# A change to a kernel

A Trainium2 kernel in raw Bass. Each change is traced through the code before it is run; then its result is given, and at the end why.

## The inputs

The reference program's inputs, by name, type and shape:

~~~text
L0_attn_a_x: float32 [4, 512, 128]
L0_attn_a_W: float32 [400, 128]
L0_attn_b_Wi: float32 [128, 128]
L0_attn_b_Wf: float32 [128, 128]
L0_attn_b_Wg: float32 [128, 128]
L0_attn_b_conv_i: float32 [128, 4]
L0_attn_b_conv_f: float32 [128, 4]
L0_attn_b_g_norm_weight: float32 [128]
L0_attn_b_Wo: float32 [128, 128]
L0_ffn_gate_w: float32 [8, 128]
L0_ffn_expert_bias: float32 [8]
L0_ffn_w1: float32 [8, 128, 352]
L0_ffn_w2: float32 [8, 352, 128]
L0_ffn_w3: float32 [8, 128, 352]
~~~

## The kernel

This version passes the check below. Parts that the changes do not touch are left out, as marked.

~~~python
from contextlib import ExitStack
import concourse.bass as bass
from concourse import mybir
F32 = mybir.dt.float32
BF16 = mybir.dt.bfloat16
I32 = mybir.dt.int32
U32 = mybir.dt.uint32
ALU = mybir.AluOpType
ACT = mybir.ActivationFunctionType
AX = mybir.AxisListType
ADD, SUB, MUL = ALU.add, ALU.subtract, ALU.mult
P = 128
B, T, C = 4, 512, 128
NT = B * T // P
TB = T // P
H, HS = 16, 8
VW = HS + 1
GH = 4
NG = H // GH
GROUPS = B * NG
NE, HID = 8, 352
HC = [(0, 128), (128, 128), (256, 96)]
HP = P * len(HC)
TOPK = 2
HT = NT // 2
JOBS = 23
ALL = 4 * JOBS
ROWS, OUTS = 12, 8
LN_EPS = 1e-5
LOG_EPS = 1e-7
CONV_K = 4
NEG = -1e30
OFF = [(i, j) for i in range(1, TB) for j in range(i)]
PAIR = {ij: n for n, ij in enumerate(OFF + [(j, j) for j in range(TB)])}
NOFF = len(OFF)
UNITS = 10
PAIRS = UNITS // 2
def unit_plan():
    plan = []
    for r in range(0, GH, 2):
        plan += [("diag", r), ("far", r), ("diag", r + 1), ("far", r + 1), ("mid", r)]
    return plan
PLAN = unit_plan()
def block_at(r, i, j):
    if i == j:
        return PLAN.index(("diag", r)), P * j
    if j == 1:
        return PLAN.index(("mid", r - r % 2)), 256 * (r % 2) + P * (i - 2)
    u = PLAN.index(("far", r))
    return (u, P * (i - 1)) if j == 0 else (u, 384)
def build(nc, x, W, Wi, Wf, Wg, conv_i, conv_f, gnw, Wo, gate_w, ebias, w1, w2, w3, out):
    x_rows = x.rearrange("b (t p) c -> p (b t) c", p=P)
    out_rows = out.rearrange("b (t p) c -> p (b t) c", p=P)
    xs_d = [nc.dram_tensor(f"scaled_rows{m}", [HT * TOPK * P, C], F32, kind="Internal").ap() for m in range(4)]
    parts_d = nc.dram_tensor("parts", [2, 2, H, 5, HS, T], BF16, kind="Internal").ap()
    gates_d = nc.dram_tensor("gates", [2, 2, H, 3, T], BF16, kind="Internal").ap()
    yr_d = [nc.dram_tensor(f"token_out{m}", [(HT * TOPK + JOBS) * P, C], F32, kind="Internal").ap() for m in range(4)]
    with ExitStack() as ctx:
        def sb(name, shape, dt=F32):
            return ctx.enter_context(nc.sbuf_tensor(name, shape, dt))
        def sem(name):
            return ctx.enter_context(nc.semaphore(name))
        ps = ctx.enter_context(nc.psum_tensor("ps", [P, 8, 512], F32))
# ... lines 64 to 68 left out
        onesb = sb("onesb", [P, P], BF16)
# ... lines 70 to 74 left out
        zeros = sb("zeros", [P, C])
# ... lines 76 to 81 left out
        WT = sb("WT", [P, 3 * C + H])
        gwT = sb("gwT", [P, NE])
        xt = sb("xt", [P, NT, C])
        xh = sb("xh", [P, NT, C])
        xT = sb("xT", [P, NT * P])
# ... lines 87 to 105 left out
        own = {"dve": (nc.vector, s_dve), "act": (nc.scalar, s_act), "pool": (nc.gpsimd, s_pool)}
        def link(ins, who="dve"):
            count[who] += 1
            engine, done = own[who]
            ins.then_inc(done, 1)
            engine.wait_ge(done, count[who])
        def bc(ap, shape):
            return ap.to_broadcast(shape)
        NORMS = [(1, 0), (1, 1), (1, 2), (1, 3), (2, 0), (2, 1), (3, 0), (3, 1), (2, 2), (2, 3), (3, 2), (3, 3)]
        def norm_number(n, b):
            return b if n == 0 else B + NORMS.index((n, b))
        def batch(b):
            return slice(TB * b, TB * b + TB)
        def norm_stats_half(hf):
            v = nc.vector
            t = slice(HT * hf, HT * hf + HT)
            for i in range(HT * hf, HT * hf + HT):
                ins = v.bn_stats(st6[:, i, :], xt[:, i, :])
            link(ins)
            for i in range(HT * hf, HT * hf + HT):
                ins = v.bn_aggr(mv[:, i, :], st6[:, i, :])
            link(ins)
            v.tensor_scalar(lnv[:, t], mv[:, t, 1], LN_EPS, None, ADD).then_inc(s_var, 1)
        def norm_root_half(hf):
            g = nc.gpsimd
            t = slice(HT * hf, HT * hf + HT)
            g.wait_ge(s_var, hf + 1)
            g.tensor_tensor(lnr[:, t], lnv[:, t], mhalf[:, :], ALU.pow).then_inc(s_std, 1)
        def norm_apply_half(hf):
            v = nc.vector
            v.wait_ge(s_std, hf + 1)
            for i in range(HT * hf, HT * hf + HT):
                v.tensor_scalar(xh[:, i, :], xt[:, i, :], mv[:, i, 0:1], lnr[:, i:i + 1], SUB, MUL).then_inc(s_norm, 1)
        def norm_stats(n, b):
            v = nc.vector
# ... lines 141 to 153 left out
        def norm_root(n, b):
            g = nc.gpsimd
            g.wait_ge(s_var, 2 + NORMS.index((n, b)) + 1)
            g.tensor_tensor(lnr[:, batch(b)], lnv[:, batch(b)], mhalf[:, 0:TB], ALU.pow).then_inc(s_std, 1)
        def norm_apply(n, b):
            v = nc.vector
            v.wait_ge(s_xTp, norm_number(n - 1, b) + 1)
            v.wait_ge(s_std, 2 + NORMS.index((n, b)) + 1)
            for i in range(TB * b, TB * b + TB):
                v.tensor_scalar(xh[:, i, :], xt[:, i, :], mv[:, i, 0:1], lnr[:, i:i + 1], SUB, MUL).then_inc(s_norm, 1)
        def turn_tensor(n, b, bank):
            pe = nc.tensor
            pe.wait_ge(s_norm, TB * (norm_number(n, b) + 1))
            for k in range(TB):
                ins = pe.transpose(ps[:, bank, P * k:P * k + P], xh[:, TB * b + k, :], ident[:, :])
            ins.then_inc(s_xTp, 1)
        def turn_scalar(n, b, bank):
            a = nc.scalar
            a.wait_ge(s_xTp, norm_number(n, b) + 1)
            stored = {1: hf_of(b), 2: 1 + hf_of(b), 3: 1 + hf_of(b)}.get(n, 0)
            if stored:
                a.wait_ge(s_xs, 32 * stored)
            a.activation(xT[:, 512 * b:512 * b + 512], ps[:, bank, :], ACT.Copy).then_inc(s_xT, 1)
        def hf_of(b):
            return b // 2
        L8 = sb("L8", [P, HT, NE])
        V8 = sb("V8", [P, HT, NE])
# ... lines 181 to 204 left out
        idh = sb("idh", [P, JOBS])
        id_in = sb("id_in", [P, 2, JOBS], U32)
        id_out = sb("id_out", [P, 2, JOBS], U32)
        jobf = sb("jobf", [P, JOBS])
        job_expert = sb("job_expert", [P, 2, JOBS], I32)
        room = sb("room", [P, (2 * B + B) * T])
        qk = room[:, 0:2 * B * T].rearrange("p (n b t) -> p n b t", n=2, b=B)
        GT = room[0:H, 2 * B * T:3 * B * T].rearrange("p (b t) -> p b t", b=B)
        w13 = room[:, 0:NE * 2 * HID].rearrange("p (e m h) -> p e m h", e=NE, m=2)
        room2 = sb("room2", [P, 2 * 3 * T])
        part = room2[:, :].bitcast(BF16).rearrange("p (a n k t) -> p a n k t", a=2, n=2, k=3)
        rest = sb("rest", [P, 2, T])
        inlane = rest[:, :, :].rearrange("p n t -> p (n t)").bitcast(BF16).rearrange("p (r l) -> p r l", r=TOPK * HT)
        tiled = sb("tiled", [P, ROWS * C])
        rows = tiled[:, :].rearrange("p (n c) -> p n c", n=ROWS)
        gp = tiled[0:H, :].bitcast(BF16).rearrange("h (n k t) -> h n k t", n=2, k=3)
        w2s = room2[:, 0:NE * len(HC) * C].rearrange("p (e k c) -> p e k c", e=NE, k=len(HC))
        att = ctx.enter_context(ExitStack())
        def asb(name, shape, dt=F32):
            return att.enter_context(nc.sbuf_tensor(name, shape, dt))
        QS = asb("QS", [102, 2, 8, T], BF16)
        KS = asb("KS", [102, 2, 8, T], BF16)
        PP = asb("PP", [P, 2, UNITS, 512])
        mx = asb("mx", [P, B, 2])
        mxa = asb("mxa", [P, B, 2])
        fs = asb("fs", [P, B])
        feps = asb("feps", [P, B])
        va = asb("va", [P, NT, H, VW])
        z = asb("z", [P, NT, H])
        az = asb("az", [P, NT, H])
        lg = asb("lg", [P, NT, H])
        Gt = asb("Gt", [P, B, TB, H])
        Ct = asb("Ct", [P, B, TB, H])
        dec = asb("dec", [P, B, NOFF, H])
        rowf = asb("rowf", [P, B, TB, H])
        gr = rest[0:H, 0, :]
        vp = asb("vp", [P, 2, NOFF, H, VW])
        A = asb("A", [P, 3, 1024])
        Wrows = A[:, 0, 0:3 * C].rearrange("p (n c) -> p n c", n=3)
        Wgr = A[0:H, 0, 3 * C:4 * C]
        gwr = A[0:NE, 0, 4 * C:5 * C]
        E = asb("E", [P, 4, 512])
        OT = asb("OT", [P, 7, P])
        tmp = asb("tmp", [P, 3, GH, VW])
        YS = asb("YS", [P, TB, H, VW])
        rn = asb("rn", [P, TB, H])
        s_wT = sem("s_wT")
        s_wTc = sem("s_wTc")
        s_qkp = sem("s_qkp")
        s_qk = sem("s_qk")
        s_vzp = sem("s_vzp")
        s_vz = sem("s_vz")
        s_l = sem("s_l")
        s_lg = sem("s_lg")
        s_gp = sem("s_gp")
        s_gt = sem("s_gt")
        s_dif = sem("s_dif")
        s_exp = sem("s_exp")
        s_gTp = sem("s_gTp")
        s_gT = sem("s_gT")
        s_mx = sem("s_mx")
        s_mxa = sem("s_mxa")
        s_fs = sem("s_fs")
        s_part = sem("s_part")
        s_gpart = sem("s_gpart")
        s_vp = sem("s_vp")
        s_store = sem("s_store")
        s_stack = [sem("s_stack0"), sem("s_stack1")]
        s_fill = sem("s_fill")
        s_zb = sem("s_zb")
        s_S = sem("s_S")
        s_A = sem("s_A")
        s_Q = sem("s_Q")
        s_D = sem("s_D")
        s_E = sem("s_E")
        s_PD = sem("s_PD")
        s_pv = sem("s_pv")
        s_Oo = sem("s_Oo")
        s_Od = sem("s_Od")
        s_OT = sem("s_OT")
        s_Y = sem("s_Y")
        s_xa = sem("s_xa")
        BK_S, BK_D, BK_OFF, BK_DIA, BK_T = 0, 4, 5, 6, 7
        NCONST = 17
        PARTS, GPARTS = 9, 5
        STACKS = 16 * 8
        STORES = 16 * 10
        def proj_sync():
            sp = nc.sync
            for b in range(B):
                sp.dma_start(xt[:, TB * b:TB * b + TB, :], x_rows[:, TB * b:TB * b + TB, :]).then_inc(s_x, 16)
            sp.dma_start(Wrows[:, :, :], W[0:3 * C, :].rearrange("(n p) c -> p n c", p=P)).then_inc(s_w, 16)
            sp.dma_start(Wgr[:, :], W[3 * C:3 * C + H, :]).then_inc(s_w, 16)
            sp.dma_start(gwr[:, :], gate_w).then_inc(s_w, 16)
            sp.dma_start(ebt[:, :], ebias.partition_broadcast(P)).then_inc(s_eb, 16)
        def fill_sync():
            sp = nc.sync
            sp.wait_ge(s_const, 4)
            for t in (QS, KS):
                rows96 = t[72:96].rearrange("p s h t -> p (s h t)").bitcast(F32).rearrange("p (n c) -> p n c", c=C)
                sp.dma_start(rows96, bc(zeros[0:24, :].unsqueeze(1), [24, rows96.shape[1], C])).then_inc(s_fill, 16)
                gates = t[96:102].rearrange("p s h (n c) -> p (s h n) c", c=P)
                sp.dma_start(gates, bc(onesb[0:6, :].unsqueeze(1), [6, gates.shape[1], P])).then_inc(s_fill, 16)
        def stack_sync(n):
            sp, b, half, slot = nc.sync, n // 2, n % 2, n % 2
            if half == 0:
                sp.wait_ge(s_part, PARTS * (b + 1))
                if b >= 2:
                    sp.wait_ge(s_stack[0], STACKS * (b - 1))
                    sp.wait_ge(s_stack[1], STACKS * (b - 1))
                for which, pieces in ((0, 3), (1, 5)):
                    for k in range(pieces):
                        sp.dma_start(parts_d[b % 2, which, :, k, :, :], part[:, b % 2, which, k % 3, :]).then_inc(s_store, 16)
                sp.wait_ge(s_gpart, GPARTS * (b + 1))
                for n2 in range(2):
                    sp.dma_start(gates_d[b % 2, n2], gp[:, n2, :, :]).then_inc(s_store, 16)
                sp.wait_ge(s_store, STORES * (b + 1))
            if n >= 2:
                sp.wait_ge(s_S, PAIRS * 2 * (n - 1))
            heads = slice(8 * half, 8 * half + 8)
            for k in range(3):
                sp.dma_start(QS[24 * k:24 * k + 24, slot, :, :],
                             parts_d[b % 2, 0, heads, 0:3, :, :].rearrange("h k d t -> (k d) h t")).then_inc(s_stack[slot], 16)
                sp.dma_start(KS[24 * k:24 * k + 24, slot, :, :],
                             parts_d[b % 2, 1, heads, k:k + 3, :, :].rearrange("h k d t -> (k d) h t")).then_inc(s_stack[slot], 16)
            if n >= 2:
                sp.wait_ge(s_D, 8 * (n - 1))
            sp.dma_start(QS[96:99, slot, :, :], gates_d[b % 2, 0, heads].rearrange("h k t -> k h t")).then_inc(s_stack[slot], 16)
            sp.dma_start(KS[99:102, slot, :, :], gates_d[b % 2, 1, heads].rearrange("h k t -> k h t")).then_inc(s_stack[slot], 16)
        def const_pool():
            g = nc.gpsimd
            def part1(t, v):
                link(g.memset(t[:], v), who="pool")
            def triangle(t, op, fill, base, pattern, cm):
                g.affine_select(out=t[:], in_=t[:], compare_op=op, fill=fill, base=base,
                                pattern=pattern, channel_multiplier=cm).then_inc(s_const, 1)
            part1(ident, 0.0)
            triangle(ident, ALU.not_equal, 1.0, 0, [[-1, P]], 1)
            part1(tri, 1.0)
            triangle(tri, ALU.is_ge, 0.0, 0, [[1, P]], -1)
            g.memset(zeros[:, :], 0.0).then_inc(s_const, 1)
            g.memset(onesb[:, :], 1.0).then_inc(s_const, 1)
            g.memset(ones[:, :], 1.0).then_inc(s_const, 1)
            g.memset(va[:, :, :, HS:VW], 1.0).then_inc(s_const, 1)
            link(g.memset(mhalf[:, :], -0.5), who="pool")
            norm_root_half(0)
            part1(identb, 0.0)
            triangle(identb, ALU.not_equal, 1.0, 0, [[-1, P]], 1)
            part1(negmask, 0.0)
            triangle(negmask, ALU.is_ge, NEG, 0, [[0, TB], [1, P]], -1)
            norm_root_half(1)
            bound_pool(0)
            part1(trib, 1.0)
            triangle(trib, ALU.is_ge, 0.0, -1, [[1, P]], -1)
            g.iota(iom8[:, :], [[1, NE]], base=-8, channel_multiplier=0, allow_small_or_imprecise_dtypes=True).then_inc(s_const, 1)
            g.iota(iojob[:, :], [[1, JOBS]], base=0, channel_multiplier=0, allow_small_or_imprecise_dtypes=True).then_inc(s_const, 1)
            g.iota(io128[:, :], [[P, HT]], base=0, channel_multiplier=0, allow_small_or_imprecise_dtypes=True).then_inc(s_const, 1)
            g.iota(iolane[:, :], [[1, P]], base=0, channel_multiplier=0, allow_small_or_imprecise_dtypes=True).then_inc(s_const, 1)
            g.iota(idhi[:, :], [[1, 1]], base=HT * TOPK, channel_multiplier=HT * TOPK, allow_small_or_imprecise_dtypes=True).then_inc(s_const, 1)
            g.iota(idpad[:, :], [[P, JOBS]], base=HT * TOPK * (P + 1), channel_multiplier=1, allow_small_or_imprecise_dtypes=True).then_inc(s_const, 1)
            g.iota(idlo[:, :, :], [[1, TOPK], [TOPK, HT]], base=0, channel_multiplier=0, allow_small_or_imprecise_dtypes=True).then_inc(s_const, 1)
            part1(carry1, 1.0)
            g.memset(carry1[:, :, 0:1], 0.0).then_inc(s_const, 1)
            for n in range(NOFF):
                decayed_pool(0, n)
            bound_pool(1)
        def bound_pool(hf):
            g = nc.gpsimd
            g.wait_ge(s_mx, 4 * (hf + 1))
            b2 = slice(2 * hf, 2 * hf + 2)
            g.partition_all_reduce(mxa[:, b2, :].rearrange("p b n -> p (b n)"), mx[:, b2, :].rearrange("p b n -> p (b n)"),
                                   P, bass.bass_isa.ReduceOp.max).then_inc(s_mxa, 1)
        def weights_tensor():
            pe = nc.tensor
            pe.wait_ge(s_const, 1)
            pe.wait_ge(s_w, 48)
            for n in range(3):
                pe.transpose(ps[:, 7, P * n:P * n + P], Wrows[:, n, :], ident[:, :])
            pe.transpose(ps[:, 7, 3 * P:3 * P + H], Wgr[:, :], ident[0:H, 0:H])
            pe.transpose(ps[:, 7, 3 * P + H:3 * P + H + NE], gwr[:, :], ident[0:NE, 0:NE]).then_inc(s_wT, 1)
        def proj_tensor(b):
# ... lines 386 to 392 left out
            for n in range(2):
                if b:
                    pe.wait_ge(s_qk, 2 * b - 1 + n)
                pe.matmul(ps[:, 2 + n, :], WT[:, C * n:C * n + C], xT[:, T * b:T * b + T],
                          start=True, stop=True).then_inc(s_qkp, 1)
            if b:
                pe.wait_ge(s_vz, 2 * b)
            for t in range(TB):
                i = TB * b + t
                ins = pe.matmul(ps[:, 4 + t // 2, 256 * (t % 2):256 * (t % 2) + C + H], xT[:, P * i:P * i + P],
                                WT[:, 2 * C:3 * C + H], start=True, stop=True)
            ins.then_inc(s_vzp, 1)
        def gates_tensor(hf):
            pe = nc.tensor
# ... lines 407 to 423 left out
        def proj_scalar(b):
            a = nc.scalar
            if b == 0:
                a.wait_ge(s_wT, 1)
                a.activation(WT[:, :], ps[:, 7, 0:3 * C + H], ACT.Copy).then_inc(s_wTc, 1)
                a.activation(gwT[:, :], ps[:, 7, 3 * C + H:3 * C + H + NE], ACT.Copy).then_inc(s_wTc, 1)
            turn_scalar(0, b, b % 2)
            for n in range(2):
                a.wait_ge(s_qkp, 2 * b + n + 1)
                a.activation(qk[:, n, b, :], ps[:, 2 + n, :], ACT.Copy).then_inc(s_qk, 1)
            a.wait_ge(s_vzp, b + 1)
            a.wait_ge(s_const, 6)
            for t in range(0, TB, 2):
# ... lines 437 to 441 left out
        def gates_scalar(hf):
            a = nc.scalar
            t = slice(HT * hf, HT * hf + HT)
            a.wait_ge(s_vz, 4 * (hf + 1))
            link(a.activation(az[:, t], z[:, t], ACT.Abs), who="act")
            link(a.activation(az[:, t], az[:, t], ACT.Exp, scale=-1.0), who="act")
            a.activation(az[:, t], az[:, t], ACT.Ln, bias=1.0).then_inc(s_l, 1)
        def decays_scalar(hf):
            a = nc.scalar
            b2 = slice(2 * hf, 2 * hf + 2)
            a.wait_ge(s_dif, hf + 1)
            a.activation(dec[:, b2], dec[:, b2], ACT.Exp).then_inc(s_exp, 1)
            a.activation(rowf[:, b2, 1:TB, :], rowf[:, b2, 1:TB, :], ACT.Exp).then_inc(s_exp, 1)
        def gates_vector(hf):
# ... lines 456 to 464 left out
            for i in range(2, TB):
                link(v.tensor_tensor(Ct[:, b2, i, :], Ct[:, b2, i - 1, :], whole[:, :, i - 1], ADD))
            v.tensor_tensor(Gt[:, b2, 1:TB, :], Ct[:, b2, 1:TB, :], own[:, :, 1:TB], ADD).then_inc(s_gt, 1)
            v.wait_ge(s_gt, hf + 1)
            n = 0
# ... lines 470 to 473 left out
        def gate_rows_vector(b):
            v = nc.vector
            v.wait_ge(s_gTp, b + 1)
            v.tensor_copy(GT[:, b, :], ps[0:H, 7, :]).then_inc(s_gT, 1)
        def bound_vector(hf):
            v = nc.vector
            for b in range(2 * hf, 2 * hf + 2):
                for n in range(2):
                    v.wait_ge(s_qk, 2 * b + n + 1)
                    v.tensor_reduce(mx[:, b, n:n + 1], qk[:, n, b, :], AX.X, ALU.max, apply_absolute_value=True).then_inc(s_mx, 1)
        def bound_scale_vector(hf):
            v = nc.vector
            b2 = slice(2 * hf, 2 * hf + 2)
            v.wait_ge(s_mxa, hf + 1)
            link(v.tensor_scalar(mxa[:, b2, :], mxa[:, b2, :], 1e-8, None, MUL))
            link(v.tensor_tensor(fs[:, b2], mxa[:, b2, 0], mxa[:, b2, 1], MUL))
            link(v.tensor_scalar(fs[:, b2], fs[:, b2], 1e-20, 1e30, ALU.max, ALU.min))
            link(v.reciprocal(fs[:, b2], fs[:, b2]))
            link(v.tensor_scalar(fs[:, b2], fs[:, b2], 1.25, 1.0, MUL, ALU.min))
            v.tensor_scalar(feps[:, b2], fs[:, b2], LOG_EPS, None, MUL).then_inc(s_fs, 1)
# ... lines 494 to 534 left out
        def decayed_pool(b, n):
            g = nc.gpsimd
            if n == 0:
                g.wait_ge(s_exp, 2 * (b // 2) + 2)
                g.wait_ge(s_vz, 2 * b + 2)
                if b >= 2:
                    g.wait_ge(s_pv, 2 * NG * (b - 1))
            j = OFF[n][1]
            g.tensor_tensor(vp[:, b % 2, n, :, :], va[:, TB * b + j, :, :],
                            bc(dec[:, b, n, :].unsqueeze(2), [P, H, VW]), MUL).then_inc(s_vp, 1)
        AT_OFF, AT_DIA = PAIRS + 3, PAIRS + 4
        AT_TAKE_OFF, AT_TAKE_DIA = PAIRS + 2, PAIRS + 3
        AT_TURN_OFF, AT_TURN_DIA = 2 * PAIRS + 1, 2 * PAIRS + 2
        LAST = PAIRS * (GROUPS + 1) + 4
        def at(U, offset, stage):
            G, n = divmod(U - offset, PAIRS)
            if 0 <= G < GROUPS and n == 0:
                stage(G)
        def heads_of(p):
            return [PLAN[u][1] for u in (2 * p, 2 * p + 1) if PLAN[u][0] == "diag"]
        def scores_tensor(G, p):
            pe = nc.tensor
            b, g = divmod(G, NG)
            n, half = 2 * b + g // 2, g % 2
            slot = n % 2
            U = PAIRS * G + p
            if p == 0 and half == 0:
                pe.wait_ge(s_stack[slot], STACKS * (b + 1))
            if U >= 2:
                pe.wait_ge(s_A, U - 1)
            for u in (2 * p, 2 * p + 1):
                kind, r = PLAN[u]
                bank = ps[:, BK_S + 2 * (U % 2) + u % 2, :]
                def block(col, width, r, j, t0):
                    h = 4 * half + r
                    return pe.matmul(bank[:, col:col + width], KS[0:96, slot, h, P * j:P * j + P],
                                     QS[0:96, slot, h, t0:t0 + width], start=True, stop=True)
                if kind == "diag":
                    for j in range(TB):
                        ins = block(P * j, P, r, j, P * j)
                elif kind == "far":
                    block(0, 384, r, 0, P)
                    ins = block(384, P, r, 2, 3 * P)
                else:
                    block(0, 256, r, 1, 2 * P)
                    ins = block(256, 256, r + 1, 1, 2 * P)
            ins.then_inc(s_S, 1)
            for r in heads_of(p):
                hh = GH * G + r
                if hh:
                    pe.wait_ge(s_E, hh)
                h = 4 * half + r
                dst = ps[:, BK_D, :]
                for j in range(TB):
                    pe.matmul(dst[:, P * j:P * j + P], KS[96:102, slot, h, P * j:P * j + P], QS[96:102, slot, h, P * j:P * j + P],
                              start=(j == 0), stop=False, skip_group_check=True)
                pe.matmul(dst, identb[:, :], negmask[:, :, :].rearrange("p j t -> p (j t)"), start=False, stop=True,
                          skip_group_check=True).then_inc(s_D, 1)
        def off_sums_tensor(G):
            pe = nc.tensor
            b, g = divmod(G, NG)
            pe.wait_ge(s_vp, NOFF * (b + 1))
            pe.wait_ge(s_Q, PAIRS * (G + 1))
            if G:
                pe.wait_ge(s_Y, 2 * G - 1)
            for n, (i, j) in enumerate(OFF):
                for r in range(GH):
                    u, col = block_at(r, i, j)
                    ins = pe.matmul(ps[32 * r:32 * r + VW, BK_OFF, P * i:P * i + P], vp[:, b % 2, n, GH * g + r, :],
                                    PP[:, G % 2, u, col:col + P], start=(n == 0), stop=False, skip_group_check=True)
            ins.then_inc(s_pv, 1)
        def diagonal_sums_tensor(G):
            pe = nc.tensor
            b, g = divmod(G, NG)
            pe.wait_ge(s_PD, GH * (G + 1))
            if G:
                pe.wait_ge(s_Y, 2 * G)
            for j in range(TB):
                for r in range(GH):
                    u, col = block_at(r, j, j)
                    ins = pe.matmul(ps[32 * r:32 * r + VW, BK_DIA, P * j:P * j + P], va[:, TB * b + j, GH * g + r, :],
                                    PP[:, G % 2, u, col:col + P], start=(j == 0), stop=False, skip_group_check=True)
            ins.then_inc(s_pv, 1)
        def turn_sums_tensor(G, part2):
            pe = nc.tensor
            pe.wait_ge(s_Od if part2 else s_Oo, G + 1)
            bank = BK_DIA if part2 else BK_OFF
            for k in range(4) if part2 else range(3):
                ins = pe.transpose(ps[:, bank, P * k:P * k + P], OT[:, (3 if part2 else 0) + k, :], ident[:, :])
            ins.then_inc(s_OT, 1)
        def heads_tensor():
# ... lines 626 to 628 left out
            pe.wait_ge(s_zb, 2)
            pe.wait_ge(s_fill, 64)
            pe.wait_ge(s_const, 8)
            for U in range(LAST):
# ... lines 633 to 662 left out
        def combine_vector(G, part2):
# ... lines 664 to 668 left out
            if not part2:
                v.tensor_tensor(tmp[:], turned[:, 0:3], bc(rowf[:, b, 1:TB, hs].unsqueeze(3), [P, 3, GH, VW]), MUL).then_inc(s_Y, 1)
                return
            v.wait_ge(s_Y, 2 * G + 1)
# ... lines 673 to 681 left out
        def square_scalar(G, p):
            a = nc.scalar
            U = PAIRS * G + p
            a.wait_ge(s_A, U + 1)
            if G >= 2 and p == 0:
                a.wait_ge(s_pv, 2 * (G - 1))
            a.activation(PP[:, G % 2, 2 * p:2 * p + 2, :].rearrange("p k t -> p (k t)"), A[:, U % 3, :], ACT.Square,
                         bias=feps[:, G // NG:G // NG + 1]).then_inc(s_Q, 1)
        def gate_scalar(G, r):
            a = nc.scalar
            hh = GH * G + r
            a.wait_ge(s_D, hh + 1)
            if hh >= 4:
                a.wait_ge(s_PD, hh - 3)
            a.activation(E[:, hh % 4, :], ps[:, BK_D, :], ACT.Exp).then_inc(s_E, 1)
        def take_sums_scalar(G, diagonal):
            a = nc.scalar
            a.wait_ge(s_pv, 2 * G + 1 + diagonal)
            if G:
                a.wait_ge(s_OT, 2 * G - 1 + diagonal)
            if diagonal:
                a.activation(OT[:, 3:7, :].rearrange("p k t -> p (k t)"), ps[:, BK_DIA, :], ACT.Copy).then_inc(s_Od, 1)
            else:
                a.activation(OT[:, 0:3, :].rearrange("p k t -> p (k t)"), ps[:, BK_OFF, P:512], ACT.Copy).then_inc(s_Oo, 1)
# ... lines 706 to 787 left out
        s_th = sem("s_th")
        s_si = sem("s_si")
        s_sg = sem("s_sg")
        s_u = sem("s_u")
        s_rec = sem("s_rec")
        s_og = sem("s_og")
        s_sq = sem("s_sq")
        s_ho = sem("s_ho")
        s_ms = sem("s_ms")
        s_rt = sem("s_rt")
        s_xr = sem("s_xr")
        BK_A, BK_B, BK_R, BK_Y, BK_F, BK_I, BK_X = 0, 1, 3, 4, 5, 6, 7
        TAIL = [81, 83, 85, 87]
        IN_HEADS = {'stats0': 28, 'apply0': 32, 'turn0': 34, 'stats1': 48, 'apply1': 51, 'turn1': 53, 'logits': 54,
                    'softmax': 55, 'exp': 56, 'top': 57, 'first': 58, 'second': 59, 'ranks': 60, 'weigh': 60, 'scale0': 61,
                    'scale1': 62, 'slots': 61, 'spread': 62, 'high': 62, 'lanes0': 63, 'lanes1': 63, 'number': 64, 'ids': 65, 'experts': 66, 'stats2': 68, 'apply2': 72, 'turn2': 74}
        ROOTS_IN_HEADS = {24: 0, 40: 1, 56: 2}
        IN_FIRST = {'stats': 4, 'apply': 5, 'turn': 6, 'logits': 7, 'softmax': 8, 'exp': 8, 'top': 9, 'first': 10, 'second': 11,
                    'ranks': 12, 'weigh': 12, 'scale': (12, 13), 'slots': 13, 'spread': 14, 'lanes': (15, 16), 'number': 17,
                    'ids': 17, 'experts': 18, 'taps': 19}
        IN_LATER = {'add x': (5, 6), 'stats x': (6, 7), 'apply x': (7, 8), 'turn x': (8, 9), 'project': (9, 10),
                    'sigmoids': (9, 10), 'recur': (9, 10), 'squares': (10, 11), 'finish': (10, 11), 'means': (10, 12), 'out': (11, 13),
                    'stats y': (12, 14), 'apply y': (13, 15), 'turn y': (14, 15),
                    'logits': 16, 'softmax': 17, 'exp': 17, 'top': 18, 'first': 18, 'second': 19, 'ranks': 19, 'weigh': 20,
                    'scale': (20, 21), 'slots': 20, 'spread': 21, 'lanes': (21, 22), 'number': 22, 'ids': 22, 'experts': 22}
        ADDS_IN_LAST = (6, 7)
        X_USES = [("turn", 1, 0), ("turn", 1, 1), ("logits", 0), ("ranks", 0), ("number", 0), ("turn", 1, 2), ("turn", 1, 3),
                  ("logits", 1), ("ranks", 1), ("number", 1)]
        for m in (1, 2):
            X_USES += [("turn", 2, 2 * m - 2), ("turn", 2, 2 * m - 1), ("means", 2 * m - 2), ("means", 2 * m - 1),
                       ("turn", 3, 2 * m - 2), ("turn", 3, 2 * m - 1), ("logits", m + 1), ("ranks", m + 1), ("number", m + 1)]
        def bank_x_tensor(*which):
            n = X_USES.index(which)
            if n == 0:
                return
            kind, k = X_USES[n - 1][0], X_USES[n - 1][-1]
            if kind == "turn":
                nc.tensor.wait_ge(s_xT, norm_number(*X_USES[n - 1][1:]) + 1)
            elif kind == "means":
                nc.tensor.wait_ge(s_ms, k + 1)
            else:
                nc.tensor.wait_ge({"logits": s_rd, "ranks": s_rk, "number": s_id}[kind], k + 1)
        def turn_x_tensor(n, b):
            bank_x_tensor("turn", n, b)
            turn_tensor(n, b, BK_X)
        def weights_sync():
            sp = nc.sync
            sp.wait_ge(s_part, PARTS * B)
            sp.wait_ge(s_gpart, GPARTS * B)
            sp.dma_start(w13[:, :, 0, 0:HID], w1.rearrange("e c h -> c e h")).then_inc(s_ww, 16)
            sp.dma_start(w13[:, :, 1, 0:HID], w3.rearrange("e c h -> c e h")).then_inc(s_ww, 16)
            sp.wait_ge(s_store, STORES * B)
            for k, (h0, hw) in enumerate(HC):
                sp.dma_start(w2s[0:hw, :, k, :], w2[:, h0:h0 + hw, :].rearrange("e p c -> p e c")).then_inc(s_ww, 16)
        def prepare_tensor(m, stage):
            pe = nc.tensor
            n, hf = 1 + 2 * (m // 2), m % 2
            if stage == "logits":
                pe.wait_ge(s_xT, norm_number(n, 2 * hf + 1) + 1)
                bank_x_tensor("logits", m)
                for i in range(HT):
                    ii = HT * hf + i
                    ins = pe.matmul(ps[:, BK_X, NE * i:NE * i + NE], xT[:, P * ii:P * ii + P], gwT[:, :], start=True, stop=True)
                ins.then_inc(s_lgp, 1)
            if stage == "ranks":
# ... lines 853 to 855 left out
                pe.matmul(ps[:, BK_X, 0:64], trib[:, :], flat, start=True, stop=True)
                pe.matmul(ps[:, BK_X, 64:128], onesb[:, :], flat, start=True, stop=True).then_inc(s_rank, 1)
            if stage == "number":
                bank_x_tensor("number", m)
# ... lines 860 to 866 left out
        def prepare_scalar(m, stage):
            a = nc.scalar
            if stage == "exp":
                a.wait_ge(s_rd, m + 1)
                a.activation(L8[:], L8[:], ACT.Exp).then_inc(s_re, 1)
            if stage == "high":
                a.wait_ge(s_eq, m + 1)
                a.activation(injobid[:, :, 0, :], injob[:], ACT.Copy, scale=idhi[:, 0:1]).then_inc(s_in, 1)
        def scale_scalar(m, part2):
            a = nc.scalar
            hf = m % 2
            a.wait_ge(s_wts, m + 1)
            for i in range(TB * part2, TB * part2 + TB):
                for k in range(TOPK):
                    ins = a.activation(xs[:, i, k, :], xh[:, HT * hf + i, :], ACT.Copy, scale=wts[:, k, i:i + 1])
            ins.then_inc(s_scaled, 1)
        def prepare_vector(m, stage):
            v = nc.vector
            hf = m % 2
            def e8(ap):
                return bc(ap.unsqueeze(2), [P, HT, NE])
            def both(ap):
                return bc(ap.unsqueeze(1), [P, TOPK, HT, NE])
            def iom():
                return bc(iom8[:, :].unsqueeze(1), [P, HT, NE])
# ... lines 892 to 936 left out
            if stage == "spread":
# ... lines 938 to 944 left out
                wide = [P, TOPK * HT, JOBS]
                v.tensor_tensor(injob[:], bc(iojob[:, :].unsqueeze(1), wide), bc(flat.unsqueeze(2), wide), ALU.is_equal).then_inc(s_eq, 1)
                v.wait_ge(s_eq, m + 1)
                v.tensor_tensor(injobid[:, :, 1, :], injob[:], bc(idlo[:].rearrange("p k t -> p (k t)").unsqueeze(2), wide), MUL).then_inc(s_in, 1)
            for k in range(TOPK):
                if stage != f"lanes{k}":
                    continue
                half = [P, HT, P]
                v.tensor_tensor(inlane[:, HT * k:HT * k + HT, :], bc(iolane[:, :].unsqueeze(1), half),
                                bc(lane[:, k, :].unsqueeze(2), half), ALU.is_equal).then_inc(s_lane, 1)
            if stage == "ids":
                v.wait_ge(s_idp, m + 1)
# ... lines 957 to 967 left out
        VECTOR_STAGES = ("softmax", "top", "first", "second", "weigh", "slots", "spread", "lanes0", "lanes1", "ids", "experts")
        def prepare_heads_tensor(U):
            for b in range(3):
                if U == IN_HEADS[f"turn{b}"]:
                    turn_x_tensor(1, b)
            for stage in ("logits", "ranks", "number"):
                if U == IN_HEADS[stage]:
                    prepare_tensor(0, stage)
        def prepare_heads_scalar(U, exp):
            if exp and U == IN_HEADS["exp"]:
                prepare_scalar(0, "exp")
            if exp and U == IN_HEADS["high"] + 1:
                prepare_scalar(0, "high")
            for k in range(2):
                if exp and U == IN_HEADS[f"scale{k}"]:
                    scale_scalar(0, k)
            for b in range(3):
                if not exp and U + 1 == IN_HEADS[f"turn{b}"]:
                    turn_scalar(1, b, BK_X)
        def prepare_heads_vector(U):
            for b in range(3):
                if U == IN_HEADS[f"stats{b}"]:
                    norm_stats(1, b)
                if U == IN_HEADS[f"apply{b}"]:
                    norm_apply(1, b)
            for stage in VECTOR_STAGES:
                if U == IN_HEADS[stage]:
                    prepare_vector(0, stage)
        def prepare_heads_pool(hh):
            if hh in ROOTS_IN_HEADS:
                norm_root(1, ROOTS_IN_HEADS[hh])
            if hh >= GROUPS * GH - ROWS + 1:
                gather_pool(hh - (GROUPS * GH - ROWS + 1))
        def scaled_sync(m):
            sp = nc.sync
            flat = xs_d[m].rearrange("(p i k) c -> p i k c", p=P, i=HT)
            for k in range(2):
                sp.wait_ge(s_scaled, 2 * m + k + 1)
                sp.dma_start(flat[:, TB * k:TB * k + TB], xs[:, TB * k:TB * k + TB]).then_inc(s_xs, 16)
        def gather_pool(J):
            g = nc.gpsimd
            m, s = divmod(J, JOBS)
            if s == 0:
                g.wait_ge(s_id, m + 1)
                g.wait_ge(s_xs, 32 * (m + 1))
            if J == 0:
                g.wait_ge(s_store, STORES * B)
            if J >= ROWS:
                g.wait_ge(s_tp, turns(J - ROWS))
            g.indirect_dma_start(rows[:, J % ROWS, :], None, xs_d[m],
                                 bass.IndirectOffsetOnAxis(ap=id_in[:, m % 2, s:s + 1], axis=0)).then_inc(s_row[J % ROWS], 16)
        def return_pool(J):
            g = nc.gpsimd
            m, s = divmod(J, JOBS)
            g.wait_ge(s_y, J + 1)
            g.indirect_dma_start(yr_d[m], bass.IndirectOffsetOnAxis(ap=id_out[:, m % 2, s:s + 1], axis=0),
                                 ysb[:, J % OUTS, :], None).then_inc(s_ret[J % OUTS], 16)
        def back_sync(layer, b):
            sp = nc.sync
            m, q = 2 * layer + b // 2, 4 * layer + b
            if b % 2 == 0:
                for k in range(OUTS):
                    sp.wait_ge(s_ret[k], 16 * len(range(k, JOBS * (m + 1), OUTS)))
            if q >= 2:
                sp.wait_ge(s_xm, q - 1)
            src = yr_d[m][0:HT * TOPK * P, :].rearrange("(p i k) c -> p i k c", p=P, i=HT)
            sp.dma_start(yb[:, b % 2], src[:, TB * (b % 2):TB * (b % 2) + TB]).then_inc(s_back[b % 2], 16)
        def add_vector(layer, b):
            v = nc.vector
            v.wait_ge(s_back[b % 2], 16 * (2 * layer + b // 2 + 1))
            y = yb[:, b % 2]
            link(v.tensor_tensor(y[:, :, 0, :], y[:, :, 0, :], y[:, :, 1, :], ADD))
            v.tensor_tensor(xt[:, batch(b), :], xt[:, batch(b), :], y[:, :, 0, :], ADD).then_inc(s_xm, 1)
        def steps(m, t):
            return (JOBS + 2) * m + t + 2
        def turns(J):
            m, s = divmod(J, JOBS)
            return steps(m, s - 1)
        def turn_tensor_step(m, t):
# ... lines 1047 to 1050 left out
            if 0 <= t - 1 < JOBS:
                J = JOBS * m + t - 1
# ... lines 1053 to 1055 left out
            if t + 1 < JOBS:
                J = JOBS * m + t + 1
# ... lines 1058 to 1060 left out
        def turn_scalar_step(m, t):
            a = nc.scalar
            n = steps(m, t)
            a.wait_ge(s_tp, n)
            if 0 <= t - 1:
                a.wait_ge(s_AB, 2 * (JOBS * m + min(t, JOBS)))
            if 0 <= t - 3:
                a.wait_ge(s_yp, JOBS * m + t - 2)
            c0, c1 = 0 if 0 <= t - 1 < JOBS else 3, 4 if t + 1 < JOBS else 3
            a.activation(turned[:, n % 2, c0:c1, :].rearrange("p c l -> p (c l)"), ps[:, BK_R, P * c0:P * c1], ACT.Copy).then_inc(s_t, 1)
        experts = {}
        def load_expert(J):
            m, s = divmod(J, JOBS)
            experts[J] = nc.tensor.value_load(job_expert[0:1, m % 2, s:s + 1], min_val=0, max_val=NE - 1)
        def up_tensor(J):
# ... lines 1076 to 1082 left out
            if J:
                pe.wait_ge(s_silu, J)
            pe.matmul(ps[:, BK_A, 0:HID], turned[:, n % 2, 3, :], w13[:, bass.ds(e, 1), 0, :].squeeze(1), start=True, stop=True).then_inc(s_AB, 1)
            if J >= 2:
                pe.wait_ge(s_hid, J - 1)
            pe.matmul(ps[:, BK_B + J % 2, 0:HID], turned[:, n % 2, 3, :], w13[:, bass.ds(e, 1), 1, :].squeeze(1), start=True, stop=True).then_inc(s_AB, 1)
            if s + 1 < JOBS:
                load_expert(J + 1)
        def down_tensor(J):
            pe = nc.tensor
            m, s = divmod(J, JOBS)
            n = steps(m, s + 1)
            e = experts[J]
            pe.wait_ge(s_t, n)
            if J:
                pe.wait_ge(s_y, J)
            for c, (h0, hw) in enumerate(HC):
                ins = pe.matmul(ps[:, BK_Y, 0:P], turned[0:hw, n % 2, c, :], w2s[0:hw, bass.ds(e, 1), c, :].squeeze(1),
                                start=(c == 0), stop=(c == len(HC) - 1))
            ins.then_inc(s_yp, 1)
        def job_tensor(J):
            pe = nc.tensor
            m, s = divmod(J, JOBS)
            if J == 0:
                pe.wait_ge(s_ww, 16 * 5)
                pe.wait_ge(s_A, PAIRS * GROUPS)
                pe.wait_ge(s_E, GROUPS * GH)
            if s == 0:
                pe.wait_ge(s_job, m + 1)
# ... lines 1112 to 1145 left out
        def silu_scalar(J):
            a = nc.scalar
            a.wait_ge(s_AB, 2 * J + 1)
            if J >= 2:
                a.wait_ge(s_hid, J - 1)
            a.activation(silu[:, J % 2, :], ps[:, BK_A, 0:HID], ACT.Silu).then_inc(s_silu, 1)
        def take_out_scalar(J):
            a = nc.scalar
            a.wait_ge(s_yp, J + 1)
            if J >= OUTS:
                a.wait_ge(s_ret[J % OUTS], 16 * (J // OUTS))
            a.activation(ysb[:, J % OUTS, :], ps[:, BK_Y, 0:P], ACT.Copy).then_inc(s_y, 1)
# ... lines 1158 to 1200 left out
        def mix_vector(J):
            v = nc.vector
            m, s = divmod(J, JOBS)
            v.wait_ge(s_silu, J + 1)
            v.wait_ge(s_AB, 2 * J + 2)
            if J >= 2:
                v.wait_ge(s_tp, steps(*divmod(J - 2, JOBS)) + 1)
            v.tensor_tensor(hid[:, J % 2, 0:HID], silu[:, J % 2, :], ps[:, BK_B + J % 2, 0:HID], MUL).then_inc(s_hid, 1)
        def job_vector(J):
            v = nc.vector
            m, s = divmod(J, JOBS)
            if J == 0:
                v.wait_ge(s_D, GROUPS * GH)
                link(v.memset(hid[:, :, HID:HP], 0.0))
            mix_vector(J)
            between_vector(m, s)
# ... lines 1217 to 1256 left out
        def rec_sync():
            sp = nc.sync
            sp.wait_ge(s_S, PAIRS * GROUPS)
            sp.wait_ge(s_D, GROUPS * GH)
            for k, w in enumerate((Wf, Wi, Wg)):
                sp.dma_start(win[:, k, :], w).then_inc(s_wh, 16)
            sp.dma_start(wout[:, :], Wo).then_inc(s_wh, 16)
            for k, w in enumerate((conv_f, conv_i)):
                sp.dma_start(cw[:, k, :, :].rearrange("p c n -> p (c n)"), w.rearrange("c n -> (c n)").partition_broadcast(P)).then_inc(s_wh, 16)
            sp.dma_start(gn[:, :], gnw.rearrange("(d a) -> d a", a=1)).then_inc(s_wh, 16)
        def taps_vector():
            v = nc.vector
            v.wait_ge(s_wh, 16 * 7)
            for k in range(2):
                for tap in range(CONV_K):
                    v.tensor_tensor(wtap[:, k, tap, :], win[:, k, :], cw[:, k, :, tap], MUL).then_inc(s_wtap, 1)
            v.tensor_scalar(gnh[:, :], gn[:, :], -0.5, None, MUL).then_inc(s_gnh, 1)
        def project_tensor(b):
# ... lines 1275 to 1287 left out
            pe.wait_ge(s_th, b + 1)
            pe.matmul(ps[:, BK_F, :], win[:, 2, :], xT[:, T * b:T * b + T], start=True, stop=True).then_inc(s_raw, 1)
        def sigmoids_scalar(b):
            a = nc.scalar
            a.wait_ge(s_raw, 3 * b + 1)
            if b >= 2:
                a.wait_ge(s_rec, b - 1)
                a.wait_ge(s_og, b - 1)
            a.activation(th[:, b % 2, :], ps[:, BK_F, :], ACT.Tanh, scale=0.5).then_inc(s_th, 1)
            a.wait_ge(s_raw, 3 * b + 2)
            a.activation(si[:, b % 2, :], ps[:, BK_I, :], ACT.Silu).then_inc(s_si, 1)
            a.wait_ge(s_raw, 3 * b + 3)
            a.activation(sg[:, b % 2, :], ps[:, BK_F, :], ACT.Silu).then_inc(s_sg, 1)
# ... lines 1301 to 1317 left out
        def squares_scalar(b):
            a = nc.scalar
            a.wait_ge(s_rec, b + 1)
            if b >= 2:
                a.wait_ge(s_ho, b - 1)
            a.activation(osq[:, b % 2, :], rec[:, b % 2, :], ACT.Square, scale=0.5).then_inc(s_sq, 1)
        def out_bank(b):
            return BK_I if b % 2 else BK_F
        def finish_tensor(b):
            pe = nc.tensor
            pe.wait_ge(s_og, b + 1)
            if b % 2 == 0:
                pe.wait_ge(s_sg, b + 2)
            for t in range(TB):
                pe.matmul(ps[:, out_bank(b), P * t:P * t + P], og[:, b % 2, P * t:P * t + P], wout[:, :], start=True, stop=True)
            pe.wait_ge(s_sq, b + 1)
            bank_x_tensor("means", b)
            for t in range(TB):
                ins = pe.matmul(ps[:, BK_X, t:t + 1], osq[:, b % 2, P * t:P * t + P], ones[:, 0:1], start=True, stop=True)
            ins.then_inc(s_ho, 1)
        def means_vector(b):
            v = nc.vector
            v.wait_ge(s_ho, b + 1)
            v.tensor_scalar(msq[:, b, :], ps[:, BK_X, 0:TB], 1.0 / C, LN_EPS, MUL, ADD).then_inc(s_ms, 1)
        def rms_pool(b):
            g = nc.gpsimd
            g.wait_ge(s_ms, b + 1)
            g.tensor_tensor(rms[:, b, :], msq[:, b, :], mhalf[:, 0:TB], ALU.pow).then_inc(s_rt, 1)
        def output_vector(b):
            v = nc.vector
            v.wait_ge(s_rt, b + 1)
            for t in range(TB):
                i = TB * b + t
                v.scalar_tensor_tensor(xt[:, i, :], ps[:, out_bank(b), P * t:P * t + P], rms[:, b, t:t + 1], xt[:, i, :], MUL, ADD).then_inc(s_xr, 1)
# ... lines 1352 to 1367 left out
        def fetch_behind(J):
            m, s = divmod(J, JOBS)
            return J - ROWS if m == 0 else max(JOBS * m - 3 + s // 2, J - 9)
        def jobs_pool():
            fetched = ROWS
            for J in range(ALL):
                m, s = divmod(J, JOBS)
                return_pool(J)
                between_pool(m, s)
                while fetched < ALL and J >= fetch_behind(fetched):
                    gather_pool(fetched)
                    fetched += 1
        block = ctx.enter_context(nc.Block())
        @block.sync
        def _(sp):
            proj_sync()
            fill_sync()
            sp.wait_ge(s_fill, 64)
            for n in range(2 * B):
                if n == 2 * B - 1:
# ... lines 1388 to 1406 left out
        def _(g):
            const_pool()
            heads_pool()
            gather_pool(ROWS - 1)
            jobs_pool()
        @block.scalar
        def _(a):
            proj_scalar(0)
            proj_scalar(1)
            gates_scalar(0)
            proj_scalar(2)
            proj_scalar(3)
            decays_scalar(0)
            gates_scalar(1)
            decays_scalar(1)
            heads_scalar()
            for J in range(len(TAIL), ALL):
                job_scalar(J)
        @block.tensor
        def _(pe):
            weights_tensor()
            proj_tensor(0)
            proj_tensor(1)
            proj_tensor(2)
            gates_tensor(0)
            proj_tensor(3)
            gates_tensor(1)
            heads_tensor()
            for J in range(len(TAIL), ALL):
                job_tensor(J)
# ... lines 1437 to 1461 left out
_INS = ['L0_attn_a_x', 'L0_attn_a_W', 'L0_attn_b_Wi', 'L0_attn_b_Wf', 'L0_attn_b_Wg', 'L0_attn_b_conv_i',
        'L0_attn_b_conv_f', 'L0_attn_b_g_norm_weight', 'L0_attn_b_Wo', 'L0_ffn_gate_w', 'L0_ffn_expert_bias',
        'L0_ffn_w1', 'L0_ffn_w2', 'L0_ffn_w3']
def kernel(**inputs):
# ... lines 1466 to 1471 left out
    for name in _INS:
        a = _np.ascontiguousarray(inputs[name])
        arrays[f"in_{name}_dram"] = a
        args.append(nc.dram_tensor(f"in_{name}_dram", a.shape, _mybir.dt.from_np(a.dtype), kind="ExternalInput").ap())
    args.append(nc.dram_tensor("out_0_dram", (B, T, C), F32, kind="ExternalOutput").ap())
# ... lines 1477 to 1480 left out
~~~

## The check

Each version is built for the chip and then run in the instruction-level simulator with its race detector on. The run must end, and the outputs must be finite and agree with the reference within bounds. A version can fail by a data race, a semaphore race, a deadlock, NaN or inf, wrong values, a read of memory that it has not written, or a refusal by the build. The simulator fills memory that was never written with NaN and refuses most reads of bytes that still belong to an earlier tile. The race detector takes semaphore waits and drains, with what follows from them, as order. Queue order serves between TensorE's matmuls and transposes, except in the row-tile case below; on another engine it does not order a compute instruction's write after an earlier compute instruction's read, whatever the distance. It also counts as data races, when nothing orders them, two engines on one PSUM bank and 32-partition quadrant, reads included; two matmuls from different row tiles of one tiling mode into one bank and quadrant; and two Pool instructions in which different Q7 cores both read or both write the same 16 partitions, the cores being counted from each operand's start partition. A wait on an engine's compute instruction covers its earlier compute instructions. Most reads of SBUF or PSUM bytes last written under another tensor's name are refused, padding included.

## Change 1, to the kernel above

~~~diff
--- before.py
+++ after.py
@@ -217,6 +217,10 @@
         inlane = rest[:, :, :].rearrange("p n t -> p (n t)").bitcast(BF16).rearrange("p (r l) -> p r l", r=TOPK * HT)
         tiled = sb("tiled", [P, ROWS * C])
         rows = tiled[:, :].rearrange("p (n c) -> p n c", n=ROWS)
+        def gate_keys(G, pair):
+            own = slice(96, 102)
+            home = (xh[own, 3 * TB:4 * TB, :].rearrange("p i c -> p (i c)"), xT[own, 3 * T:4 * T]) if G % 2 else                 (tiled[own, 8 * C:12 * C], xT[own, 2 * T:3 * T])
+            return home[pair].bitcast(BF16).rearrange("p (h t) -> p h t", h=2)
         gp = tiled[0:H, :].bitcast(BF16).rearrange("h (n k t) -> h n k t", n=2, k=3)
         w2s = room2[:, 0:NE * len(HC) * C].rearrange("p (e k c) -> p e k c", e=NE, k=len(HC))
         att = ctx.enter_context(ExitStack())
@@ -271,6 +275,7 @@
         s_store = sem("s_store")
         s_stack = [sem("s_stack0"), sem("s_stack1")]
         s_fill = sem("s_fill")
+        s_keys = [sem("s_keys0"), sem("s_keys1")]
         s_zb = sem("s_zb")
         s_S = sem("s_S")
         s_A = sem("s_A")
@@ -287,7 +292,7 @@
         BK_S, BK_D, BK_OFF, BK_DIA, BK_T = 0, 4, 5, 6, 7
         NCONST = 17
         PARTS, GPARTS = 9, 5
-        STACKS = 16 * 8
+        STACKS = 16 * 7
         STORES = 16 * 10
         def proj_sync():
             sp = nc.sync
@@ -303,8 +308,28 @@
             for t in (QS, KS):
                 rows96 = t[72:96].rearrange("p s h t -> p (s h t)").bitcast(F32).rearrange("p (n c) -> p n c", c=C)
                 sp.dma_start(rows96, bc(zeros[0:24, :].unsqueeze(1), [24, rows96.shape[1], C])).then_inc(s_fill, 16)
-                gates = t[96:102].rearrange("p s h (n c) -> p (s h n) c", c=P)
-                sp.dma_start(gates, bc(onesb[0:6, :].unsqueeze(1), [6, gates.shape[1], P])).then_inc(s_fill, 16)
+            wide = KS[96:102].rearrange("p s h t -> p (s h t)").bitcast(F32).rearrange("p (n c) -> p n c", c=C)
+            sp.dma_start(wide, bc(zeros[0:6, :].unsqueeze(1), [6, wide.shape[1], C])).then_inc(s_fill, 16)
+            gates = QS[96:102].rearrange("p s h (n c) -> p (s h n) c", c=P)
+            sp.dma_start(gates, bc(onesb[0:6, :].unsqueeze(1), [6, gates.shape[1], P])).then_inc(s_fill, 16)
+            ones_sync(0, 0)
+        def ones_sync(G, pair):
+            gates = gate_keys(G, pair)[0:3].rearrange("p h (n c) -> p (h n) c", c=P)
+            nc.sync.dma_start(gates, bc(onesb[0:3, :].unsqueeze(1), [3, gates.shape[1], P])).then_inc(s_keys[G % 2], 16)
+        def keys_sync(G):
+            sp, b = nc.sync, G // NG
+            if G == 0:
+                sp.wait_ge(s_vzp, 3)
+                ones_sync(0, 1)
+            if G == 1:
+                sp.wait_ge(s_vzp, 4)
+                ones_sync(1, 0)
+                ones_sync(1, 1)
+            if G >= 2:
+                sp.wait_ge(s_D, GH * (G - 1))
+            for pair in range(2):
+                h = GH * (G % NG) + 2 * pair
+                sp.dma_start(gate_keys(G, pair)[3:6], gates_d[b % 2, 1, h:h + 2].rearrange("h k t -> k h t")).then_inc(s_keys[G % 2], 16)
         def stack_sync(n):
             sp, b, half, slot = nc.sync, n // 2, n % 2, n % 2
             if half == 0:
@@ -321,16 +346,16 @@
                 sp.wait_ge(s_store, STORES * (b + 1))
             if n >= 2:
                 sp.wait_ge(s_S, PAIRS * 2 * (n - 1))
+                sp.wait_ge(s_D, 8 * (n - 1))
             heads = slice(8 * half, 8 * half + 8)
             for k in range(3):
                 sp.dma_start(QS[24 * k:24 * k + 24, slot, :, :],
                              parts_d[b % 2, 0, heads, 0:3, :, :].rearrange("h k d t -> (k d) h t")).then_inc(s_stack[slot], 16)
                 sp.dma_start(KS[24 * k:24 * k + 24, slot, :, :],
                              parts_d[b % 2, 1, heads, k:k + 3, :, :].rearrange("h k d t -> (k d) h t")).then_inc(s_stack[slot], 16)
-            if n >= 2:
-                sp.wait_ge(s_D, 8 * (n - 1))
             sp.dma_start(QS[96:99, slot, :, :], gates_d[b % 2, 0, heads].rearrange("h k t -> k h t")).then_inc(s_stack[slot], 16)
-            sp.dma_start(KS[99:102, slot, :, :], gates_d[b % 2, 1, heads].rearrange("h k t -> k h t")).then_inc(s_stack[slot], 16)
+            keys_sync(2 * n)
+            keys_sync(2 * n + 1)
         def const_pool():
             g = nc.gpsimd
             def part1(t, v):
@@ -560,6 +585,8 @@
             U = PAIRS * G + p
             if p == 0 and half == 0:
                 pe.wait_ge(s_stack[slot], STACKS * (b + 1))
+            if p == 0:
+                pe.wait_ge(s_keys[G % 2], 16 * 2 * (G // 2 + 2))
             if U >= 2:
                 pe.wait_ge(s_A, U - 1)
             for u in (2 * p, 2 * p + 1):
@@ -567,8 +594,8 @@
                 bank = ps[:, BK_S + 2 * (U % 2) + u % 2, :]
                 def block(col, width, r, j, t0):
                     h = 4 * half + r
-                    return pe.matmul(bank[:, col:col + width], KS[0:96, slot, h, P * j:P * j + P],
-                                     QS[0:96, slot, h, t0:t0 + width], start=True, stop=True)
+                    return pe.matmul(bank[:, col:col + width], KS[:, slot, h, P * j:P * j + P],
+                                     QS[:, slot, h, t0:t0 + width], start=True, stop=True)
                 if kind == "diag":
                     for j in range(TB):
                         ins = block(P * j, P, r, j, P * j)
@@ -586,7 +613,7 @@
                 h = 4 * half + r
                 dst = ps[:, BK_D, :]
                 for j in range(TB):
-                    pe.matmul(dst[:, P * j:P * j + P], KS[96:102, slot, h, P * j:P * j + P], QS[96:102, slot, h, P * j:P * j + P],
+                    pe.matmul(dst[:, P * j:P * j + P], gate_keys(G, r // 2)[:, r % 2, P * j:P * j + P], QS[96:102, slot, h, P * j:P * j + P],
                               start=(j == 0), stop=False, skip_group_check=True)
                 pe.matmul(dst, identb[:, :], negmask[:, :, :].rearrange("p j t -> p (j t)"), start=False, stop=True,
                           skip_group_check=True).then_inc(s_D, 1)
@@ -800,7 +827,7 @@
         TAIL = [81, 83, 85, 87]
         IN_HEADS = {'stats0': 28, 'apply0': 32, 'turn0': 34, 'stats1': 48, 'apply1': 51, 'turn1': 53, 'logits': 54,
                     'softmax': 55, 'exp': 56, 'top': 57, 'first': 58, 'second': 59, 'ranks': 60, 'weigh': 60, 'scale0': 61,
-                    'scale1': 62, 'slots': 61, 'spread': 62, 'high': 62, 'lanes0': 63, 'lanes1': 63, 'number': 64, 'ids': 65, 'experts': 66, 'stats2': 68, 'apply2': 72, 'turn2': 74}
+                    'scale1': 62, 'slots': 61, 'spread': 62, 'high': 62, 'lanes0': 63, 'lanes1': 63, 'number': 64, 'ids': 65, 'experts': 66, 'stats2': 68, 'apply2': 72, 'turn2': 77}
         ROOTS_IN_HEADS = {24: 0, 40: 1, 56: 2}
         IN_FIRST = {'stats': 4, 'apply': 5, 'turn': 6, 'logits': 7, 'softmax': 8, 'exp': 8, 'top': 9, 'first': 10, 'second': 11,
                     'ranks': 12, 'weigh': 12, 'scale': (12, 13), 'slots': 13, 'spread': 14, 'lanes': (15, 16), 'number': 17,
~~~

### Trace

1. The diff, in order.
 - `gate_keys`: views partitions 96..101 of `xh`, `xT`, `tiled` as bf16 `[6, 2, 512]`.
 - `s_keys`: two new semaphores.
 - `STACKS` goes from 16*8 to 16*7.
 - `fill_sync`: `KS[96:102]` becomes zeros, `QS[96:102]` ones, plus `ones_sync(0, 0)`.
 - `ones_sync`, `keys_sync`: new DMAs of ones and gate rows.
 - `stack_sync`: the `s_D` wait moves up, the `KS[99:102]` DMA goes, two `keys_sync` calls follow.
 - `scores_tensor`: a wait on `s_keys`; score matmuls take all 102 rows; the gate matmul's stationary operand is `gate_keys`.
 - `turn2` moves from 74 to 77.

2. Shapes. Each home is 512 fp32, so 1024 bf16, so 2 heads by 512. `tiled[own, 8*C:12*C]` is columns 1024..1535 of 1536. `xh` tiles 12..15 are 512 columns. Views stay in the tensors that own them, so no name changes. The gate matmul pairs partitions 96..101 with `QS[96:102]`, both bf16 and both starting at 96. Does the order agree? Key rows 0..2 are ones against QS gates at 96..98, and key rows 3..5 are gates against QS ones at 99..101, as before. G=5, r=3: pair 1, h = 4*1+2 = 6, index 1, so head 7 = `4*half + r` with half 1. It agrees.

3. Do the extra six score rows add anything? `wide` is 2*8*512 bf16 = 4096 fp32 = 32*128 zeros per partition, and no DMA writes `KS[96:102]` afterwards. QS there holds gate pieces or ones. Each product is zero provided the gates are finite, which they already had to be for the gate matmul. `s_fill` has four DMAs, 64, and PE waits `s_fill` 64. QS gates arrive under `s_stack`: 3+3+1 = 7 DMAs, matching `STACKS`. Written before read.

4. Are QS rows 96..101, now read by scores, overwritten early? `stack_sync(2)` waits `s_S` 10 and `s_D` 8; G=0 and 1 are U=0..9 and heads 0..7, so every reader of slot 0 is done. For n=7: 60 and 48, covering groups up to 11, which include slot 1's last users 10 and 11. Closed.

5. `s_keys` counts. Even: ones 32, then 32 for each even G. G=0 waits 16*2*2 = 64, G=2 waits 96, G=14 waits 288 = 32+8*32. Odd is the same, with G=15 at 288. Can another increment meet a wait? G=2's DMAs are issued after `s_D` >= 4, which needs G=0's matmuls, issued after PE passed 64. G=15 waits `s_D` 56, covering group 13. Every wait needs all increments issued so far. No ambiguity.

6. Overwriting keys: G writes partitions 99..101 of the home of G-2 after `s_D` >= 4*(G-1), so groups through G-2 are done. Ones lie on 96..98 and are disjoint. Closed.

7. First use of the homes. `tiled` at 96..101: `gp` covers partitions 0..15 only, and `ones_sync(0,0)` follows `s_const` 4, which includes `onesb`. `xT` batch 2 is last read by `proj_tensor(2)`, whose final matmul raises `s_vzp` to 3. `xT` batch 3 and `xh` batch 3 are covered by `s_vzp` 4, since transposes precede on PE; the Trainium skill's TensorE page says matmuls complete in program order. Part of `proj_tensor`, `gates_tensor` and `parts_vector` is left out; no other printed line reads these regions there.

8. Later writers. Does `turn_scalar(1,2)` overwrite `xT` 1024..1535 while G=14 reads it? The plan has diagonals at units 0, 2, 5, 7, so r=0..3 fall at p=0, 1, 2, 3 and G=14's last gate matmul is at U=73. The transposes at U=77 come after on PE, and the scalar copy waits `s_xTp` 7. Ordered. Batch 3's `xT` and `xh` are rewritten at job stages 6 and 5; the vector has waited `s_D` 64 in `job_vector(0)`, and the scalar copy waits for PE transposes issued after every gate matmul.

9. `tiled` columns 1024..1535 and the gathers: `prepare_heads_pool` issues J = hh-53, so J=8 (columns 1024..1151) at hh=61, while G=14's heads are 56..59. Pool work on hh=60 follows `s_E` 61, hence `s_D` 61, if `heads_pool` consumes `E` head by head; that body is left out. J=0..7 stay below column 1024. Its printed counters, `s_PD` per head against `E[:, hh % 4]`, support the order.

10. `gates_d` reuse. Its stores for b=2 wait on `s_stack`, which no longer covers key reads. Can `gates_d[0]` be overwritten while keys of G=0..3 are still loading? Before `stack_sync(4)` the same queue passed `keys_sync(7)`, which waits `s_D` 24: groups through 5, whose matmuls waited for their keys. For b=3, `keys_sync(11)` waits 40, groups through 9, covering 4..7. Closed by transitivity.

11. Deadlock at the start: `stack_sync(0)` now blocks on `s_vzp` 4. Stores for b=0 are already issued and waited, and PE runs `proj_tensor(3)` before `heads_tensor`; its printed waits are on scalar work. No cycle is seen.

12. Deadlock late: `keys_sync(15)` needs `s_D` 56. Suppose `scaled_sync(0)` follows it on this queue (that part is left out) and Pool stops in `gather_pool(0)` at hh=53. Then `s_PD` is at least 53. D of hh=55 needs `s_E` 55, and gate 54 needs `s_PD` 51. `diagonal_sums_tensor(11)` at U=64 needs 48. PE reaches U=68, 56 is met, and the queue moves on. With `scaled_sync` earlier nothing changes.

13. Does `turn2` at 77 stall? Scalar at U=76 waits for PE at 77, where `scores_tensor` needs `s_E` 62, from head 61, at p=1, U=76. `turn1` at 53 has the same relation: `s_E` 43 from head 42 at U=52. `turn_sums_tensor(13, 1)` at 77 needs `s_Od` 14, taken at U=73. Bank 7's previous use, `number` at 64, is waited through `s_id`. The next use of batch 2's `xT` is in the jobs.

14. Forecast: no fault survives. The riskiest new access is the `xT` batch 2 home against `turn_scalar(1, 2, BK_X)`, closed by `a.wait_ge(s_xTp, norm_number(n, b) + 1)` with the transposes now at U=77, after U=73. What remains open is in the bodies left out. The version should pass.

Verdict before the run: it passes the check (chance of passing: 86 in 100).

### Result

The version failed with a data race.

~~~text
RaceCondition: Single-core race (core 0)
WRITE(xT) without proper synchronization with prior op WRITE(xT) that updates s_keys1 to 256, but this WRITE only waited on s_keys1 >= 224. The prior op is SDMA packets on HWDGE queue of SP (qSPDynamicHW) engines 0,1,2 (#132 on engine 0).
Prior Instruction I-226 :  SP DMACopy out=[dt.bfloat16@xT_set+408576:[[4096, 3], [512, 2], [1, 512]]] in=[dt.bfloat16@gates_set+82944:[[512, 3], [1536, 2], [1, 512]]] queue=qSPDynamicHW mode=Copy oob_is_err=True cce_op=AluOpType.bypass single_packet=False ant_dge_precooked=True  update:S[s_keys1]+=16
Current Instruction I-1813 : ACT Activation out=[dt.float32@xT_set+1536:[[2048, 128], [1, 128]]] in=[dt.float32@xh_set+768:[[2048, 128], [1, 128]], 0, dt.float32@wts_set+6:[[16, 128], [1, 1]], 0] func=ActivationFunctionType.Copy 
~~~

## Trying a fix

The message pairs I-226, an SP load of gate rows into `xT` that brings `s_keys1` to 256, with I-1813, an ACT copy into `xT` from column 1536 that waited for 224. The odd semaphore is 224 after G=11 and 256 after G=13. The copy reads `xh` tile 6 and `wts` 6, which is `scale_scalar(0, 1)` at U=62, so `xs` is likely a view of all 2048 `xT` columns. The fault is the `home` line: `xT` homes must last through G=15. Delaying `scale1` would hold up the gathers from hh=53. A repair needs other bytes: `room` columns 5632..6143 lie past `w13`, and `xh` batch 2 suits even pair 0, done at U=71. The `xh` rewrite and the `tiled` gather get explicit `s_D` waits.

~~~diff
--- before.py
+++ after.py
@@ -159,4 +159,6 @@
             v = nc.vector
             v.wait_ge(s_xTp, norm_number(n - 1, b) + 1)
+            if (n, b) == (1, 2):
+                v.wait_ge(s_D, GH * (GROUPS - 2) + 2)
             v.wait_ge(s_std, 2 + NORMS.index((n, b)) + 1)
             for i in range(TB * b, TB * b + TB):
@@ -220,5 +222,5 @@
         def gate_keys(G, pair):
             own = slice(96, 102)
-            home = (xh[own, 3 * TB:4 * TB, :].rearrange("p i c -> p (i c)"), xT[own, 3 * T:4 * T]) if G % 2 else                 (tiled[own, 8 * C:12 * C], xT[own, 2 * T:3 * T])
+            home = (xh[own, 3 * TB:4 * TB, :].rearrange("p i c -> p (i c)"), room[own, NE * 2 * HID:3 * B * T]) if G % 2 else (xh[own, 2 * TB:3 * TB, :].rearrange("p i c -> p (i c)"), tiled[own, 8 * C:12 * C])
             return home[pair].bitcast(BF16).rearrange("p (h t) -> p h t", h=2)
         gp = tiled[0:H, :].bitcast(BF16).rearrange("h (n k t) -> h n k t", n=2, k=3)
@@ -313,5 +315,5 @@
             gates = QS[96:102].rearrange("p s h (n c) -> p (s h n) c", c=P)
             sp.dma_start(gates, bc(onesb[0:6, :].unsqueeze(1), [6, gates.shape[1], P])).then_inc(s_fill, 16)
-            ones_sync(0, 0)
+            ones_sync(0, 1)
         def ones_sync(G, pair):
             gates = gate_keys(G, pair)[0:3].rearrange("p h (n c) -> p (h n) c", c=P)
@@ -321,5 +323,5 @@
             if G == 0:
                 sp.wait_ge(s_vzp, 3)
-                ones_sync(0, 1)
+                ones_sync(0, 0)
             if G == 1:
                 sp.wait_ge(s_vzp, 4)
@@ -1040,4 +1042,6 @@
             if J == 0:
                 g.wait_ge(s_store, STORES * B)
+            if J == 8:
+                g.wait_ge(s_D, GH * (GROUPS - 1))
             if J >= ROWS:
                 g.wait_ge(s_tp, turns(J - ROWS))
~~~

No key home lies in `xT` any more, so the `xs` copies meet none. `s_D` 58 precedes the `xh` batch 2 rewrite at U=72, and `s_D` 60 precedes the first gather into `tiled` column 1024. The `s_keys` counts and the memory total are unchanged. Left-out aliases of `xh` or `room`, or a deadlock of the later SP queue that the race hid, remain possible but look less likely than a pass. Chance of passing: 77 in 100.

The patched version passed the check.

The run confirms that moving the homes out of `xT` clears the race; the patched version was not run on a chip. The patch cures the fault and keeps every gate key outside `KS`. The `s_D` waits for 58 and 60 were not tested alone. The second may repeat order that left-out `heads_pool` gives. `'turn2': 77` stays, though its `xT` home is gone; 74 was not tried.

## Why change 1 failed

The check's rule decides: two engines' writes to the same bytes need an order between them that semaphore waits or drains give, under whatever names the bytes go. Here `scale_scalar(0, 1)` waits on `s_wts` alone, and by the message its copy is ordered only after an `s_keys1` of 224, so nothing orders it against the load of G=13's keys. In the passing kernel the gate keys stood in `KS`, and `xT` held none during the heads.

A chip would very likely be harmed (not run): `scale1` also covers the ones on partitions 96..98, which no later DMA restores, so the gate matmuls of pair 1 (r=2 and 3) in G=13 to 15 would use scaled rows. The Trainium skill's architecture overview also says that engines synchronize only through semaphores.

The trace in hindsight. Step 8 went wrong, and no step visited `scale_scalar`. Step 8 tested only `turn_scalar(1,2)` and the batch 3 rewrites as later writers of `xT`. It was assumed that a buffer is touched only under its own name.

The declaration of `xs` is not printed, but `turn_scalar` does `a.wait_ge(s_xs, 32 * stored)` before writing `xT`, and `s_xs` is raised by `scaled_sync` reading `xs`. Nothing else printed in that activation needs such a wait, so it points to shared bytes. `xs` holds 8*2*128 = 2048 columns, exactly the width of `xT`, and the message's column 1536 is that of `xs[:, 6, 0, :]`. `'scale1': 62` could then be set against G=12 at U=60..64 before any run.

Step 14 named the right buffer with the wrong writer, `turn_scalar(1, 2, BK_X)`, and its forecast that no fault survives was false. The counts in step 5 hold.

To carry over. When a change parks data in an idle buffer, list every view that shares its bytes, and take a wait on another name's semaphore before a write to it as a sign of such a view; then place each view's writers against the last use of the parked data.
